# A change to a kernel

A Trainium2 kernel in Tile. Each change is traced through the code before it is run; then its result is given, and at the end why.

## The kernel

This version passes the check below.

~~~python
from contextlib import ExitStack
import concourse.bass as bass
import concourse.tile as tile
from concourse import mybir
from concourse.masks import make_identity
from concourse._compat import with_exitstack
F32 = mybir.dt.float32
U8 = mybir.dt.uint8
I32 = mybir.dt.int32
AF = mybir.ActivationFunctionType
OP = mybir.AluOpType
AX = mybir.AxisListType
P = 128
SLOPE = 0.2
EPS = 1e-5
TINY = 1e-37
HEADS = [8, 4, 1, 8]
SELF = [True, True, False, False]
ELU = [False, True, True, False]
BANK = 512
@with_exitstack
def kernel_body(ctx: ExitStack, tc: tile.TileContext, x, adjT, ws, avs, out):
    nc = tc.nc
    N, F = x.shape
    NT = (N + P - 1) // P
    KC = F // P
    NL = len(HEADS)
    HF = F // 2
    def rows(t):
        return min(P, N - t * P)
    def width(blks):
        return len(blks) * P
    def split(n):
        cuts = [(NT * i + n - 1) // n for i in range(n + 1)]
        return [list(range(a, b)) for a, b in zip(cuts, cuts[1:])]
    EARLY = 11
    CHUNKS = [split(2), split(2), split(6), split(2)]
    WMAX = max(len(b) for c in CHUNKS for b in c) * P
    const = ctx.enter_context(tc.tile_pool(name="const", bufs=1))
    wpool = ctx.enter_context(tc.tile_pool(name="wpool", bufs=1))
    vpool = ctx.enter_context(tc.tile_pool(name="vpool", bufs=NT + EARLY))
    cpool = ctx.enter_context(tc.tile_pool(name="cpool", bufs=2))
    xpool = ctx.enter_context(tc.tile_pool(name="xpool", bufs=15))
    apool = ctx.enter_context(tc.tile_pool(name="apool", bufs=3))
    mpool = ctx.enter_context(tc.tile_pool(name="mpool", bufs=4))
    epool = ctx.enter_context(tc.tile_pool(name="epool", bufs=4))
    work = ctx.enter_context(tc.tile_pool(name="work", bufs=2))
    small = ctx.enter_context(tc.tile_pool(name="small", bufs=4))
    dram = ctx.enter_context(tc.tile_pool(name="dram", bufs=1, space=bass.MemoryType.DRAM))
    ps_o = ctx.enter_context(tc.tile_pool(name="ps_o", bufs=5, space=bass.MemoryType.PSUM))
    ps_t = ctx.enter_context(tc.tile_pool(name="ps_t", bufs=1, space=bass.MemoryType.PSUM))
    ps_v = ctx.enter_context(tc.tile_pool(name="ps_v", bufs=1, space=bass.MemoryType.PSUM))
    ident = const.tile([P, P], F32, name="ident")
    make_identity(nc, ident)
    minus_half = const.tile([P, 1], F32, name="minus_half")
    nc.gpsimd.memset(minus_half, -0.5)
    ones = const.tile([P, 1], F32, name="ones")
    nc.gpsimd.memset(ones, 1.0)
    loops_d = [dram.tile([rows(t), NT * P], U8, name=f"loops_{t}") for t in range(NT)]
    plain_d = [dram.tile([rows(t), NT * P], U8, name=f"plain_{t}") for t in range(NT)]
    x_d = [[x[t * P:t * P + rows(t), :] for t in range(NT)]]
    for l in range(1, NL):
        x_d.append([dram.tile([rows(t), F], F32, name=f"x_{l}_{t}") for t in range(NT)])
    x_d.append([out[t * P:t * P + rows(t), :] for t in range(NT)])
    def first_mask(t, blks):
        p, c0, wd = rows(t), blks[0] * P, width(blks)
        a = epool.tile([P, WMAX], I32, name="a", tag="e")
        real = min(N - c0, wd)
        nc.sync.dma_start(a[:p, :real], adjT[t * P:t * P + p, c0:c0 + real])
        m = mpool.tile([P, WMAX], U8, name="m")
        nc.vector.tensor_scalar(m[:p, :real], a[:p, :real], 0.0, None, OP.is_gt)
        if real < wd:
            nc.gpsimd.memset(m[:p, real:wd], 1)
        if t in blks:
            d0 = t * P - c0
            dg = work.tile([P, P], U8, name="dg")
            nc.vector.tensor_copy(dg[:p, :p], m[:p, d0:d0 + p])
            loop = work.tile([P, P], F32, name="loop")
            nc.vector.tensor_tensor(loop[:p, :p], a[:p, d0:d0 + p], ident[:p, :p], OP.add)
            nc.vector.tensor_scalar(m[:p, d0:d0 + p], loop[:p, :p], 0.0, None, OP.is_gt)
            nc.sync.dma_start(plain_d[t][:, t * P:t * P + p], dg[:p, :p])
            if d0:
                nc.sync.dma_start(plain_d[t][:, c0:t * P], m[:p, :d0])
            if d0 + p < wd:
                nc.sync.dma_start(plain_d[t][:, t * P + p:c0 + wd], m[:p, d0 + p:wd])
        else:
            nc.sync.dma_start(plain_d[t][:, c0:c0 + wd], m[:p, :wd])
        nc.sync.dma_start(loops_d[t][:, c0:c0 + wd], m[:p, :wd])
        return m
    def load_mask(l, t, blks):
        p, c0, wd = rows(t), blks[0] * P, width(blks)
        m = mpool.tile([P, WMAX], U8, name="m")
        nc.sync.dma_start(m[:p, :wd], (loops_d if SELF[l] else plain_d)[t][:, c0:c0 + wd])
        return m
    class Layer:
        def __init__(self, l):
            self.l, self.H, self.D = l, HEADS[l], F // HEADS[l]
            H, D = self.H, self.D
            self.DV = D + 1 if H > 1 else D
            self.w = wpool.tile([P, KC, 2, HF + 8], F32, name="w")
            for s in range(2):
                nc.scalar.dma_start(self.w[:, :, s, :HF],
                                    ws[l][:, s * HF:(s + 1) * HF].rearrange("(k p) n -> p k n", p=P))
            for s in range(2):
                av = work.tile([P, F], F32, name="av", tag="xn")
                nc.scalar.dma_start(av, bass.AP(tensor=avs[l].tensor, offset=avs[l].offset + s * F,
                                                ap=[[0, P], [1, F]]))
                for k in range(KC):
                    prod = work.tile([P, F], F32, name="prod", tag="y")
                    nc.vector.tensor_mul(prod.rearrange("p (s n) -> p s n", s=2),
                                         self.w[:, k, :, :HF],
                                         av.rearrange("p (s n) -> p s n", s=2))
                    nc.vector.tensor_reduce(self.w[:, k, s, HF:HF + H],
                                            prod.rearrange("p (h d) -> p h d", d=D), AX.X, OP.add)
            self.ab = cpool.tile([P, NT, 2, 8], F32, name="ab")
            nc.gpsimd.memset(self.ab, 0.0)
            self.c = cpool.tile([P, NT, 8], F32, name="c")
            self.hs = cpool.tile([P, NT, KC], F32, name="hs")
            self.aT = dram.tile([NT * H, P], F32, name=f"aT_{l}")
            self.vs = [None] * NT
        def project(self, t, xt):
            l, H, D, p = self.l, self.H, self.D, rows(t)
            st = small.tile([P, nc.vector.BN_STATS_DIM], F32, name="st")
            nc.vector.bn_stats(st[:p], xt[:p])
            mv = small.tile([P, nc.vector.BN_AGGR_DIM], F32, name="mv")
            nc.vector.bn_aggr(mv[:p], st[:p])
            ve = small.tile([P, 1], F32, name="ve")
            nc.gpsimd.tensor_scalar_add(ve[:p], mv[:p, 1:2], EPS)
            rstd = small.tile([P, 1], F32, name="rstd")
            nc.gpsimd.tensor_tensor(rstd[:p], ve[:p], minus_half[:p], OP.pow)
            xn = work.tile([P, F], F32, name="xn")
            nc.vector.tensor_scalar(xn[:p], xt[:p], mv[:p, 0:1], rstd[:p], OP.subtract, OP.mult)
            pt = ps_t.tile([P, KC, P], F32, name="pt")
            for k in range(KC):
                nc.tensor.transpose(pt[:, k, :p], xn[:p, k * P:(k + 1) * P], ident[:p, :p])
            hT = work.tile([P, KC, P], F32, name="hT")
            nc.scalar.activation(hT[:, :, :p], pt[:, :, :p], AF.Relu)
            if not SELF[l]:
                nc.vector.tensor_reduce(self.hs[:, t, :], hT[:, :, :p], AX.X, OP.add)
            pv = ps_v.tile([P, 2, BANK], F32, name="pv")
            for s in range(2):
                for k in range(KC):
                    nc.tensor.matmul(pv[:p, s, :HF + H], hT[:, k, :p], self.w[:, k, s, :HF + H],
                                     start=(k == 0), stop=(k == KC - 1))
            nc.scalar.activation(self.c[:p, t, :H], pv[:p, 1, HF:HF + H], AF.Exp, scale=SLOPE)
            nc.scalar.activation(self.ab[:p, t, :, :H], pv[:p, :, HF:HF + H], AF.Exp, scale=1.0 - SLOPE)
            v = vpool.tile([P, 9 * 65], F32, name="v")
            if H == 1:
                nc.vector.tensor_scalar(v[:p, :F].rearrange("p (s n) -> p s n", s=2), pv[:p, :, :HF],
                                        self.c[:p, t, 0:1], None, OP.mult)
            else:
                vh = v[:p, :H * (D + 1)].rearrange("p (h d) -> p h d", h=H)
                nc.vector.tensor_tensor(
                    vh[:, :, :D].rearrange("p (s h) d -> p s h d", s=2),
                    pv[:p, :, :HF].rearrange("p s (h d) -> p s h d", d=D),
                    self.c[:p, t, :H].rearrange("p (s h) -> p s h", s=2).unsqueeze(3)
                    .to_broadcast([p, 2, H // 2, D]), OP.mult)
                nc.gpsimd.tensor_copy(vh[:, :, D], self.c[:p, t, :H])
                if H == 8:
                    nc.gpsimd.memset(v[:, H * (D + 1):], 0.0)
            self.vs[t] = v
        def targets(self, tiles):
            H = self.H
            n = len(tiles) * H
            flat = work.tile([P, P], F32, name="flat")
            nc.gpsimd.tensor_copy(flat[:, :n].rearrange("p (t h) -> p t h", h=H),
                                  self.ab[:, tiles[0]:tiles[-1] + 1, 0, :H])
            pt = ps_t.tile([P, KC, P], F32, name="pt")
            nc.tensor.transpose(pt[:n, 0, :], flat[:, :n], ident)
            aTs = work.tile([P, P], F32, name="aTs")
            nc.vector.tensor_copy(aTs[:n], pt[:n, 0, :])
            nc.sync.dma_start(self.aT[tiles[0] * H:tiles[0] * H + n, :], aTs[:n])
        def target_row(self, h, blks):
            a = apool.tile([P, WMAX], F32, name="arow")
            src = bass.AP(tensor=self.aT.tensor, offset=self.aT.offset + (blks[0] * self.H + h) * P,
                          ap=[[0, P], [self.H * P, len(blks)], [1, P]])
            nc.sync.dma_start(a[:, :len(blks) * P].rearrange("p (t n) -> p t n", n=P), src)
            return a
        def mean(self):
            hm = small.tile([P, KC], F32, name="hm")
            nc.vector.tensor_reduce(hm, self.hs.rearrange("p t k -> p k t"), AX.X, OP.add)
            nc.vector.tensor_scalar(hm, hm, 1.0 / N, None, OP.mult)
            pv = ps_v.tile([P, 2, BANK], F32, name="pv")
            for s in range(2):
                for k in range(KC):
                    nc.tensor.matmul(pv[:, s, :HF], hm[:, k:k + 1].to_broadcast([P, P]),
                                     self.w[:, k, s, :HF], start=(k == 0), stop=(k == KC - 1))
            mean = cpool.tile([P, F], F32, name="mean", bufs=1)
            nc.vector.tensor_copy(mean.rearrange("p (s n) -> p s n", s=2), pv[:, :, :HF])
            return mean
    def twice(ap, gap):
        return bass.AP(tensor=ap.tensor, offset=ap.offset,
                       ap=[list(ap.ap[0]), [gap, 2], list(ap.ap[-1])])
    def elu(y, r, wd):
        neg = work.tile([P, F], F32, name="neg", bufs=1)
        nc.vector.tensor_scalar_min(neg[:r, :wd], y[:r, :wd], 0.0)
        th = work.tile([P, F], F32, name="th", bufs=1)
        nc.scalar.activation(th[:r, :wd], neg[:r, :wd], AF.Tanh, scale=0.5)
        nc.scalar.activation(neg[:r, :wd], neg[:r, :wd], AF.Exp)
        nc.vector.scalar_tensor_tensor(th[:r, :wd], neg[:r, :wd], 1.0, th[:r, :wd], OP.add, OP.mult)
        nc.vector.scalar_tensor_tensor(y[:r, :wd], y[:r, :wd], 0.0, th[:r, :wd], OP.max, OP.add)
    def attend(L, blks, heads, per_bank, xs, us, mean, first):
        l, H, D, DV = L.l, L.H, L.D, L.DV
        wd = width(blks)
        arows = [L.target_row(h, blks) for h in heads]
        every = [(h, b) for h in heads for b in blks]
        slots = [every[i:i + per_bank] for i in range(0, len(every), per_bank)]
        po = [ps_o.tile([P, BANK], F32, name="po") for _ in slots]
        where = {hb: (o, i * DV) for o, s in zip(po, slots) for i, hb in enumerate(s)}
        acc = None
        if H == 1:
            acc = work.tile([P, 5 * P], F32, name="acc", bufs=1)
            nc.gpsimd.memset(acc[:, :wd], 0.0)
        for t in range(NT):
            p = rows(t)
            m = first_mask(t, blks) if first else load_mask(l, t, blks)
            for h, arow in zip(heads, arows):
                e = epool.tile([P, WMAX], F32, name="e")
                nc.scalar.activation(e[:p, :wd], arow[:p, :wd], AF.Relu, bias=-1.0,
                                     scale=L.ab[:p, t, 1, h:h + 1])
                nc.vector.scalar_tensor_tensor(e[:p, :wd], e[:p, :wd], 1.0, m[:p, :wd], OP.add, OP.mult)
                if acc is not None:
                    nc.vector.scalar_tensor_tensor(acc[:p, :wd], e[:p, :wd], L.c[:p, t, h:h + 1],
                                                   acc[:p, :wd], OP.mult, OP.add)
                for b in blks:
                    o, o0 = where[h, b]
                    e0 = (b - blks[0]) * P
                    dst, mov = o[:, o0:o0 + DV], L.vs[t][:p, h * DV:(h + 1) * DV]
                    if H == 8:
                        dst = twice(dst, per_bank * DV - o0)
                        mov = twice(mov, (H - h) * DV)
                    nc.tensor.matmul(dst, e[:p, e0:e0 + P], mov,
                                     start=(t == 0 and o0 == 0), stop=(t == NT - 1),
                                     skip_group_check=True)
        den1 = None
        if acc is not None:
            den1 = ps_v.tile([P, 2, BANK], F32, name="pv")
            for i, b in enumerate(blks):
                nc.tensor.matmul(den1[:, 0, i:i + 1], acc[:, i * P:(i + 1) * P], ones, start=(i == 0),
                                 stop=True, skip_group_check=True)
        for o, slot in zip(po, slots):
            n = len(slot)
            if den1 is not None:
                i0 = slot[0][1] - blks[0]
                den = den1[:, 0, i0:i0 + n]
            else:
                den = o[:, :n * DV].rearrange("p (b d) -> p b d", d=DV)[:, :, D]
            rden = small.tile([P, 8], F32, name="rden")
            if SELF[l]:
                nc.vector.reciprocal(rden[:, :n], den)
            else:
                for i, (h, b) in enumerate(slot):
                    if h == 0:
                        nc.vector.tensor_scalar(us[b][:rows(b)], den[:rows(b), i:i + 1], 0.0, None, OP.is_equal)
                nc.vector.tensor_scalar_max(rden[:, :n], den, TINY)
                nc.vector.reciprocal(rden[:, :n], rden[:, :n])
            for i, (h, b) in enumerate(slot):
                r = rows(b)
                xc = xs[b][:r, h * D:(h + 1) * D]
                num = o[:r, i * DV:i * DV + D]
                if ELU[l]:
                    y = work.tile([P, F], F32, name="y")
                    nc.vector.tensor_scalar(y[:r, :D], num, rden[:r, i:i + 1], None, OP.mult)
                    if not SELF[l]:
                        nc.vector.scalar_tensor_tensor(y[:r, :D], mean[:r, h * D:(h + 1) * D], us[b][:r],
                                                       y[:r, :D], OP.mult, OP.add)
                    elu(y, r, D)
                    nc.vector.tensor_add(xc, xc, y[:r, :D])
                else:
                    nc.vector.scalar_tensor_tensor(xc, num, rden[:r, i:i + 1], xc, OP.mult, OP.add)
    def load_x(l, t):
        xt = xpool.tile([P, F], F32, name="xt")
        nc.sync.dma_start(xt[:rows(t)], x_d[l][t])
        return xt
    L = Layer(0)
    for tiles in CHUNKS[0]:
        for t in tiles:
            L.project(t, load_x(0, t))
        L.targets(tiles)
    for l in range(NL):
        H = L.H
        nxt = Layer(l + 1) if l + 1 < NL else None
        mean = None if SELF[l] else L.mean()
        group = 2 if H == 8 else 1
        per_bank = BANK // L.DV - (1 if H == 8 else 0)
        late = []
        for ci, blks in enumerate(CHUNKS[l]):
            xs = {b: load_x(l, b) for b in blks}
            us = {b: small.tile([P, 1], F32, name="u", bufs=NT) for b in blks} if not SELF[l] else {}
            for h0 in range(0, H, group):
                attend(L, blks, range(h0, h0 + group), per_bank, xs, us, mean, l == 0 and h0 == 0)
            for b in blks:
                r = rows(b)
                if not SELF[l] and not ELU[l]:
                    nc.vector.scalar_tensor_tensor(xs[b][:r], mean[:r], us[b][:r], xs[b][:r], OP.mult, OP.add)
                nc.scalar.dma_start(x_d[l + 1][b], xs[b][:r])
                if nxt is not None and (b < EARLY or b in CHUNKS[l][-1]):
                    nxt.project(b, xs[b])
            if nxt is not None and (blks[-1] < EARLY or blks is CHUNKS[l][-1]):
                nxt.targets(blks)
            elif nxt is not None:
                late.append(blks)
        for blks in late:
            for b in blks:
                if b >= EARLY:
                    nxt.project(b, load_x(l + 1, b))
            nxt.targets(blks)
        L = nxt
def kernel(x, adj, L0_gnn_W, L0_gnn_a_src, L0_gnn_a_dst, L1_gnn_W, L1_gnn_a_l, L1_gnn_a_r, L2_gnn_W,
           L2_gnn_attn, L3_gnn_W, L3_gnn_a):
    import numpy as np
    import concourse.bacc as bacc
    from concourse.bass_utils import run_bass_kernel_spmd
    def pair(a, b):
        return np.ascontiguousarray(np.stack([np.asarray(a).reshape(-1), np.asarray(b).reshape(-1)]))
    W0, W3 = np.asarray(L0_gnn_W), np.asarray(L3_gnn_W)
    a2, a3 = np.asarray(L2_gnn_attn), np.asarray(L3_gnn_a)
    F, d3 = W0.shape[1], W3.shape[2]
    arrays = {
        "x": np.asarray(x),
        "adjT": np.ascontiguousarray(np.asarray(adj).T),
        "w0": np.ascontiguousarray(W0.T),
        "w1": np.asarray(L1_gnn_W),
        "w2": np.asarray(L2_gnn_W),
        "w3": np.ascontiguousarray(W3.transpose(1, 0, 2)).reshape(F, -1),
        "a0": pair(L0_gnn_a_src, L0_gnn_a_dst),
        "a1": pair(L1_gnn_a_l, L1_gnn_a_r),
        "a2": pair(a2[:F], a2[F:]),
        "a3": pair(a3[:, :d3], a3[:, d3:]),
    }
    arrays = {f"in_{k}": np.ascontiguousarray(v) for k, v in arrays.items()}
    nc = bacc.Bacc("TRN2", target_bir_lowering=False, num_devices=1)
    aps = {k: nc.dram_tensor(k, v.shape, mybir.dt.from_np(v.dtype), kind="ExternalInput").ap()
           for k, v in arrays.items()}
    out = nc.dram_tensor("out", arrays["in_x"].shape, F32, kind="ExternalOutput").ap()
    with tile.TileContext(nc) as tc:
        kernel_body(tc, aps["in_x"], aps["in_adjT"], [aps[f"in_w{l}"] for l in range(4)],
                              [aps[f"in_a{l}"] for l in range(4)], out)
    r = run_bass_kernel_spmd(nc, [arrays], core_ids=[0])
    return r.results[0]["out"]
~~~

## The check

Each version is built for the chip and then run in the instruction-level simulator with its race detector on. The run must end, and the outputs must be finite and agree with the reference within bounds. A version can fail by a data race, a semaphore race, a deadlock, NaN or inf, wrong values, a read of memory that it has not written, or a refusal by the build. The simulator fills memory that was never written with NaN and refuses most reads of bytes that still belong to an earlier tile. Tile gives a tile its slot at its first write; tiles of one tag take their slots in the order in which the code first writes them, while other ready work may be reordered; a deadlock over slots is found when the kernel is built.

## Change 1, to the kernel above

~~~diff
--- before.py
+++ after.py
@@ -2,6 +2,7 @@
 import concourse.bass as bass
 import concourse.tile as tile
 from concourse import mybir
+from concourse.ap import dram_disjoint_views
 from concourse.masks import make_identity
 from concourse._compat import with_exitstack
 F32 = mybir.dt.float32
@@ -18,10 +19,17 @@
 SELF = [True, True, False, False]
 ELU = [False, True, True, False]
 BANK = 512
+KMAX = 40
+SEGS = 16
+CAPS = [36, 25, 23, 22, 21, 21, 20, 20, 19, 19, 18, 18, 17, 17, 17, 16, 16, 15, 15, 15, 14, 14, 13, 13, 12, 11]
+BOOST = 4096.0
+FAR = -30000.0
+ROW = 528
+GROUP = 4
 @with_exitstack
-def kernel_body(ctx: ExitStack, tc: tile.TileContext, x, adjT, ws, avs, out):
+def tile_gat_dense(ctx: ExitStack, tc: tile.TileContext, x, adjT, ws, avs, out):
     nc = tc.nc
-    N, F = x.shape
+    N, F = adjT.shape[0], x.shape[1]
     NT = (N + P - 1) // P
     KC = F // P
     NL = len(HEADS)
@@ -43,7 +51,7 @@
     xpool = ctx.enter_context(tc.tile_pool(name="xpool", bufs=15))
     apool = ctx.enter_context(tc.tile_pool(name="apool", bufs=3))
     mpool = ctx.enter_context(tc.tile_pool(name="mpool", bufs=4))
-    epool = ctx.enter_context(tc.tile_pool(name="epool", bufs=4))
+    epool = ctx.enter_context(tc.tile_pool(name="epool", bufs=3))
     work = ctx.enter_context(tc.tile_pool(name="work", bufs=2))
     small = ctx.enter_context(tc.tile_pool(name="small", bufs=4))
     dram = ctx.enter_context(tc.tile_pool(name="dram", bufs=1, space=bass.MemoryType.DRAM))
@@ -306,6 +314,290 @@
                     nxt.project(b, load_x(l + 1, b))
             nxt.targets(blks)
         L = nxt
+class Weights:
+    def __init__(self, nc, pool, work, l, ws, avs):
+        F = ws[l].shape[0]
+        HF, KC = F // 2, F // P
+        self.l, self.H, self.D = l, HEADS[l], F // HEADS[l]
+        self.w = pool.tile([P, KC, 2, HF + 8], F32, name="w")
+        for s in range(2):
+            nc.scalar.dma_start(self.w[:, :, s, :HF],
+                                ws[l][:, s * HF:(s + 1) * HF].rearrange("(k p) n -> p k n", p=P))
+        for s in range(2):
+            av = work.tile([P, F], F32, name="av", tag="xn")
+            nc.scalar.dma_start(av, bass.AP(tensor=avs[l].tensor, offset=avs[l].offset + s * F,
+                                            ap=[[0, P], [1, F]]))
+            for k in range(KC):
+                prod = work.tile([P, F], F32, name="prod", tag="y")
+                nc.vector.tensor_mul(prod.rearrange("p (s n) -> p s n", s=2), self.w[:, k, :, :HF],
+                                     av.rearrange("p (s n) -> p s n", s=2))
+                nc.vector.tensor_reduce(self.w[:, k, s, HF:HF + self.H],
+                                        prod.rearrange("p (h d) -> p h d", d=self.D), AX.X, OP.add)
+def normed(nc, xt, small, work, half):
+    st = small.tile([P, nc.vector.BN_STATS_DIM], F32, name="st")
+    nc.vector.bn_stats(st, xt)
+    mv = small.tile([P, nc.vector.BN_AGGR_DIM], F32, name="mv")
+    nc.vector.bn_aggr(mv, st)
+    ve = small.tile([P, 1], F32, name="ve")
+    nc.vector.tensor_scalar_add(ve, mv[:, 1:2], EPS)
+    rstd = small.tile([P, 1], F32, name="rstd")
+    nc.gpsimd.tensor_tensor(rstd, ve, half, OP.pow)
+    xn = work.tile([P, xt.shape[1]], F32, name="xn")
+    nc.vector.tensor_scalar(xn, xt, mv[:, 0:1], rstd, OP.subtract, OP.mult)
+    return xn
+def projected(nc, W, xn, ident, ps_t, ps_v, work):
+    F = xn.shape[1]
+    HF, KC, H = F // 2, F // P, W.H
+    pt = ps_t.tile([P, KC, P], F32, name="pt")
+    for k in range(KC):
+        nc.tensor.transpose(pt[:, k, :], xn[:, k * P:(k + 1) * P], ident)
+    hT = work.tile([P, KC, P], F32, name="hT")
+    nc.scalar.activation(hT, pt, AF.Relu)
+    pv = ps_v.tile([P, 2, BANK], F32, name="pv")
+    for s in range(2):
+        for k in range(KC):
+            nc.tensor.matmul(pv[:, s, :HF + H], hT[:, k, :], W.w[:, k, s, :HF + H],
+                             start=(k == 0), stop=(k == KC - 1))
+    v = work.tile([P, ROW], F32, name="v")
+    nc.scalar.activation(v[:, :F].rearrange("p (s n) -> p s n", s=2), pv[:, :, :HF], AF.Copy)
+    nc.vector.tensor_copy(v[:, F:ROW].rearrange("p (s h) -> p s h", s=2)[:, :, :H], pv[:, :, HF:HF + H])
+    return v
+@with_exitstack
+def tile_gat_stack(ctx: ExitStack, tc: tile.TileContext, x, adj, adjT, ws, avs, out):
+    nc = tc.nc
+    NP, F = x.shape
+    N = adjT.shape[0]
+    NT = NP // P
+    NL = len(HEADS)
+    SEG = NP // SEGS
+    BINS = KMAX + 1
+    LIST = KMAX + 1
+    const = ctx.enter_context(tc.tile_pool(name="const", bufs=1))
+    dram = ctx.enter_context(tc.tile_pool(name="dram", bufs=1, space=bass.MemoryType.DRAM))
+    lists_d = dram.tile([NP, LIST], I32, name="lists")
+    lists_v = dram_disjoint_views(lists_d[:, :], NT)
+    tabs = [dram.tile([NP + 1, ROW], F32, name=f"tab{i}") for i in range(2)]
+    tabs_v = [dram_disjoint_views(t[:, :], NT) for t in tabs]
+    ident = const.tile([P, P], F32, name="ident")
+    make_identity(nc, ident)
+    half = const.tile([P, 1], F32, name="half")
+    nc.gpsimd.memset(half, -0.5)
+    idx = const.tile([P, NT, LIST], I32, name="idx")
+    bad = const.tile([1, 1], I32, name="bad")
+    with ExitStack() as c1:
+        once = c1.enter_context(tc.tile_pool(name="once", bufs=1))
+        wpool = c1.enter_context(tc.tile_pool(name="w0", bufs=1))
+        apool = c1.enter_context(tc.tile_pool(name="adj", bufs=2))
+        big = c1.enter_context(tc.tile_pool(name="big", bufs=3))
+        work = c1.enter_context(tc.tile_pool(name="work0", bufs=2))
+        small = c1.enter_context(tc.tile_pool(name="small0", bufs=4))
+        ps_t = c1.enter_context(tc.tile_pool(name="ps_t0", bufs=1, space=bass.MemoryType.PSUM))
+        ps_v = c1.enter_context(tc.tile_pool(name="ps_v0", bufs=1, space=bass.MemoryType.PSUM))
+        ps_n = c1.enter_context(tc.tile_pool(name="ps_n", bufs=4, space=bass.MemoryType.PSUM))
+        pad = once.tile([1, ROW], F32, name="pad")
+        nc.gpsimd.memset(pad[:, :F], 0.0)
+        nc.gpsimd.memset(pad[:, F:], FAR)
+        for t in tabs:
+            nc.sync.dma_start(t[NP:NP + 1, :], pad)
+        keys_i = apool.tile([P, NP], I32, name="a")
+        nc.gpsimd.iota(keys_i, [[-1, NP]], base=NP, channel_multiplier=0)
+        keys = once.tile([P, NP], F32, name="keys")
+        nc.vector.tensor_copy(keys, keys_i)
+        boost = once.tile([P, P], F32, name="boost")
+        nc.vector.tensor_scalar(boost, ident, BOOST, None, OP.mult)
+        top = once.tile([P, NT, KMAX], F32, name="top")
+        total = once.tile([P, NT], F32, name="total")
+        W = Weights(nc, wpool, work, 0, ws, avs)
+        for t in range(NT):
+            a = apool.tile([P, NP], I32, name="a")
+            nc.sync.dma_start(a, adj[t * P:(t + 1) * P, :])
+            key = apool.tile([P, NP], F32, name="key")
+            nc.vector.scalar_tensor_tensor(key, a, 0.0, keys, OP.is_gt, OP.mult, accum_out=total[:, t:t + 1])
+            dg = key[:, t * P:(t + 1) * P]
+            nc.vector.tensor_add(dg, dg, boost)
+            cand = small.tile([P, SEGS * 8], F32, name="cand")
+            for g in range(SEGS):
+                nc.vector.max(cand[:, g * 8:(g + 1) * 8], key[:, g * SEG:(g + 1) * SEG])
+            for r in range(0, KMAX, 8):
+                nc.vector.max(top[:, t, r:r + 8], cand)
+                if r + 8 < KMAX:
+                    nc.vector.match_replace(cand, top[:, t, r:r + 8], cand, -1.0)
+            xt = work.tile([P, F], F32, name="xt")
+            nc.scalar.dma_start(xt, x[t * P:(t + 1) * P, :])
+            v = projected(nc, W, normed(nc, xt, small, work, half), ident, ps_t, ps_v, work)
+            nc.sync.dma_start(tabs_v[0][t][t * P:(t + 1) * P, :], v)
+        flat = top.rearrange("p t k -> p (t k)")
+        nc.vector.tensor_scalar(flat, flat, 0.0, None, OP.max)
+        deg = small.tile([P, NT], F32, name="deg", bufs=1)
+        cap = big.tile([P, NT * BINS], F32, name="b")
+        nc.vector.tensor_scalar(cap[:, :NT * KMAX], flat, 0.0, None, OP.is_gt)
+        nc.vector.tensor_reduce(deg, cap[:, :NT * KMAX].rearrange("p (t k) -> p t k", k=KMAX), AX.X, OP.add)
+        held = small.tile([P, NT], F32, name="held", bufs=1)
+        nc.vector.tensor_reduce(held, top, AX.X, OP.add)
+        nc.vector.tensor_scalar(top[:, :, 0], top[:, :, 0], -BOOST, None, OP.add)
+        lists = once.tile([P, NT, LIST], I32, name="lists_s")
+        nc.vector.tensor_scalar(lists[:, :, :KMAX], top, -1.0, float(NP), OP.mult, OP.add)
+        nc.gpsimd.iota(lists[:, :, KMAX], [[P, NT]], base=0, channel_multiplier=1)
+        wrong = small.tile([P, 3], F32, name="wrong", bufs=1)
+        m1 = small.tile([P, NT], F32, name="m1", bufs=1)
+        nc.vector.scalar_tensor_tensor(m1, held, -BOOST, total, OP.add, OP.not_equal)
+        nc.vector.tensor_reduce(wrong[:, 0:1], m1, AX.X, OP.add)
+        own = small.tile([P, NT], F32, name="own", bufs=1)
+        nc.vector.tensor_copy(own, lists[:, :, KMAX])
+        first = small.tile([P, NT], F32, name="first", bufs=1)
+        nc.vector.tensor_copy(first, lists[:, :, 0])
+        nc.vector.scalar_tensor_tensor(own, own, float(N) - 0.5, own, OP.is_gt, OP.add)
+        nc.vector.tensor_tensor(m1, own, first, OP.not_equal)
+        nc.vector.tensor_reduce(wrong[:, 1:2], m1, AX.X, OP.add)
+        bins = small.tile([P, BINS], F32, name="bins", bufs=1)
+        bins_i = small.tile([P, BINS], I32, name="bins_i", bufs=1)
+        nc.gpsimd.iota(bins_i, [[-1, BINS]], base=KMAX, channel_multiplier=0)
+        nc.vector.tensor_copy(bins, bins_i)
+        BT = BINS * NT
+        o = big.tile([P, BT], F32, name="b")
+        nc.vector.tensor_tensor(o.rearrange("p (b t) -> p b t", t=NT),
+                                deg.unsqueeze(1).to_broadcast([P, BINS, NT]),
+                                bins.unsqueeze(2).to_broadcast([P, BINS, NT]), OP.is_equal)
+        upper = once.tile([P, P], F32, name="upper")
+        nc.gpsimd.memset(upper, 1.0)
+        nc.gpsimd.affine_select(upper, upper, [[1, P]], OP.is_gt, 0.0, base=0, channel_multiplier=-1)
+        ones = once.tile([P, P], F32, name="ones")
+        nc.gpsimd.memset(ones, 1.0)
+        before = once.tile([P, BT], F32, name="before")
+        run = [once.tile([P, BT + 1], F32, name=f"run{i}") for i in range(2)]
+        nc.vector.memset(run[0][:, 0:1], 0.0)
+        for c0 in range(0, BT, BANK):
+            c1_ = min(BT, c0 + BANK)
+            pn = ps_n.tile([P, BANK], F32, name="pn")
+            nc.tensor.matmul(pn[:, :c1_ - c0], upper, o[:, c0:c1_], start=True, stop=True)
+            nc.vector.tensor_copy(before[:, c0:c1_], pn[:, :c1_ - c0])
+            pn = ps_n.tile([P, BANK], F32, name="pn")
+            nc.tensor.matmul(pn[:, :c1_ - c0], ones, o[:, c0:c1_], start=True, stop=True)
+            nc.scalar.activation(run[0][:, 1 + c0:1 + c1_], pn[:, :c1_ - c0], AF.Copy)
+        step, at = 1, 0
+        while step < BT:
+            src, dst = run[at], run[1 - at]
+            nc.gpsimd.tensor_copy(dst[:, :step], src[:, :step])
+            nc.vector.tensor_add(dst[:, step:BT], src[:, step:BT], src[:, :BT - step])
+            step, at = 2 * step, 1 - at
+        nc.vector.tensor_add(before, before, run[at][:, :BT])
+        nc.vector.tensor_mul(before, before, o)
+        rank = small.tile([P, NT], F32, name="rank", bufs=1)
+        nc.vector.tensor_reduce(rank, before.rearrange("p (b t) -> p t b", t=NT), AX.X, OP.add)
+        rank_i = once.tile([P, NT], I32, name="rank_i")
+        nc.vector.tensor_copy(rank_i, rank)
+        for t in range(NT):
+            nc.gpsimd.indirect_dma_start(
+                out=lists_v[t], out_offset=bass.IndirectOffsetOnAxis(ap=rank_i[:, t:t + 1], axis=0),
+                in_=lists[:, t, :], in_offset=None)
+        nc.sync.dma_start(idx, lists_d.rearrange("(t p) k -> p t k", p=P))
+        limit = big.tile([P, NT * BINS], F32, name="b")
+        limit = limit[:, :NT * KMAX].rearrange("p (t k) -> p t k", k=KMAX)
+        nc.gpsimd.memset(limit, 0.0)
+        for t in range(NT):
+            nc.gpsimd.memset(limit[:, t, CAPS[t]:], 1.0)
+        over = big.tile([P, NT * BINS], F32, name="b")
+        over = over[:, :NT * KMAX].rearrange("p (t k) -> p t k", k=KMAX)
+        nc.vector.scalar_tensor_tensor(over, idx[:, :, :KMAX], NP - 0.5, limit, OP.is_lt, OP.mult)
+        nc.vector.tensor_reduce(wrong[:, 2:3], over, AX.XY, OP.add)
+        pn = ps_n.tile([P, BANK], F32, name="pn")
+        nc.tensor.matmul(pn[0:1, :3], ones[:, 0:1], wrong, start=True, stop=True)
+        worst = small.tile([1, 1], F32, name="worst", bufs=1)
+        nc.vector.tensor_reduce(worst, pn[0:1, :3], AX.X, OP.max)
+        nc.vector.tensor_copy(bad, worst)
+    with tc.If(nc.values_load(bad[0:1, 0:1]) > 0) as cond:
+        tile_gat_dense(tc, x[:N, :], adjT, ws, avs, out)
+    with cond.Else():
+        tile_gat_lists(tc, x, ws, avs, out, ident, half, idx, tabs, tabs_v)
+@with_exitstack
+def tile_gat_lists(ctx: ExitStack, tc: tile.TileContext, x, ws, avs, out, ident, half, idx, tabs, tabs_v):
+    nc = tc.nc
+    NP, F = x.shape
+    NT = NP // P
+    NL = len(HEADS)
+    xpool = ctx.enter_context(tc.tile_pool(name="xpool", bufs=1))
+    wpool = ctx.enter_context(tc.tile_pool(name="wpool", bufs=2))
+    gpool = ctx.enter_context(tc.tile_pool(name="gpool", bufs=10))
+    spool = ctx.enter_context(tc.tile_pool(name="spool", bufs=3))
+    work = ctx.enter_context(tc.tile_pool(name="work", bufs=2))
+    small = ctx.enter_context(tc.tile_pool(name="small", bufs=4))
+    ps_o = ctx.enter_context(tc.tile_pool(name="ps_o", bufs=3, space=bass.MemoryType.PSUM))
+    ps_t = ctx.enter_context(tc.tile_pool(name="ps_t", bufs=2, space=bass.MemoryType.PSUM))
+    ps_v = ctx.enter_context(tc.tile_pool(name="ps_v", bufs=1, space=bass.MemoryType.PSUM))
+    xs = [xpool.tile([P, F], F32, name=f"x{t}") for t in range(NT)]
+    ids = [idx[:, t, KMAX:KMAX + 1] for t in range(NT)]
+    def gather(out_, table, which):
+        nc.gpsimd.indirect_dma_start(out=out_, out_offset=None, in_=table,
+                                     in_offset=bass.IndirectOffsetOnAxis(ap=which, axis=0))
+    def fetch(l, t):
+        groups = []
+        for k0 in range(0, CAPS[t], GROUP):
+            g = gpool.tile([P, GROUP, ROW], F32, name="g")
+            n = min(GROUP, CAPS[t] - k0)
+            for q in range(n):
+                gather(g[:, q, :], tabs[l % 2], idx[:, t, k0 + q:k0 + q + 1])
+            groups.append((k0, n, g))
+        return groups
+    def elu(y):
+        neg = work.tile([P, F], F32, name="neg", bufs=1)
+        nc.vector.tensor_scalar_min(neg, y, 0.0)
+        th = work.tile([P, F], F32, name="th", bufs=1)
+        nc.scalar.activation(th, neg, AF.Tanh, scale=0.5)
+        nc.scalar.activation(neg, neg, AF.Exp)
+        nc.vector.scalar_tensor_tensor(th, neg, 1.0, th, OP.add, OP.mult)
+        nc.vector.scalar_tensor_tensor(y, y, 0.0, th, OP.max, OP.add)
+    def attend(l, t, groups):
+        H, D, K = HEADS[l], F // HEADS[l], CAPS[t]
+        s = small.tile([P, 8], F32, name="s")
+        nc.vector.tensor_copy(s[:, :H], groups[0][2][:, 0, F:F + H])
+        wt = spool.tile([P, KMAX, 8], F32, name="wt")
+        po = ps_o.tile([P, BANK], F32, name="po")
+        for k0, n, g in groups:
+            z = small.tile([P, GROUP, 8], F32, name="z")
+            nc.vector.tensor_tensor(z[:, :n, :H], g[:, :n, F + 8:F + 8 + H],
+                                    s[:, :H].unsqueeze(1).to_broadcast([P, n, H]), OP.add)
+            nc.vector.scalar_tensor_tensor(z[:, :n, :H], z[:, :n, :H], SLOPE, z[:, :n, :H], OP.mult, OP.max)
+            w = wt[:, k0:k0 + n, :H]
+            nc.scalar.activation(w, z[:, :n, :H], AF.Exp)
+            if H == 1:
+                for q in range(n):
+                    nc.scalar.activation(g[:, q, :F], g[:, q, :F], AF.Copy, scale=wt[:, k0 + q, 0:1])
+            else:
+                v = g[:, :n, :F].rearrange("p k (h d) -> p k h d", h=H)
+                nc.vector.tensor_tensor(v, v, w.unsqueeze(3).to_broadcast([P, n, H, D]), OP.mult)
+            for q in range(n):
+                nc.tensor.matmul(po, ident, g[:, q, :F], start=(k0 + q == 0), stop=(k0 + q == K - 1))
+        den = small.tile([P, 8], F32, name="den")
+        nc.vector.tensor_reduce(den[:, :H], wt[:, :K, :H].rearrange("p k h -> p h k"), AX.X, OP.add)
+        nc.vector.tensor_scalar_max(den[:, :H], den[:, :H], TINY)
+        nc.vector.reciprocal(den[:, :H], den[:, :H])
+        y = work.tile([P, F], F32, name="y")
+        nc.vector.tensor_tensor(y.rearrange("p (h d) -> p h d", h=H), po.rearrange("p (h d) -> p h d", h=H),
+                                den[:, :H].unsqueeze(2).to_broadcast([P, H, D]), OP.mult)
+        if ELU[l]:
+            elu(y)
+        nc.vector.tensor_add(xs[t], xs[t], y)
+    def finish(l, t, W):
+        if W is None:
+            nc.gpsimd.indirect_dma_start(out=out_v[t], out_offset=bass.IndirectOffsetOnAxis(ap=ids[t], axis=0),
+                                         in_=xs[t], in_offset=None)
+            return
+        v = projected(nc, W, normed(nc, xs[t], small, work, half), ident, ps_t, ps_v, work)
+        nc.gpsimd.indirect_dma_start(out=tabs_v[(l + 1) % 2][t],
+                                     out_offset=bass.IndirectOffsetOnAxis(ap=ids[t], axis=0),
+                                     in_=v, in_offset=None)
+    out_v = dram_disjoint_views(out, NT)
+    for l in range(NL):
+        W = Weights(nc, wpool, work, l + 1, ws, avs) if l + 1 < NL else None
+        if l == 0:
+            gather(xs[0], x, ids[0])
+        ahead = fetch(l, 0)
+        for t in range(NT):
+            if l == 0 and t + 1 < NT:
+                gather(xs[t + 1], x, ids[t + 1])
+            now, ahead = ahead, fetch(l, t + 1) if t + 1 < NT else None
+            attend(l, t, now)
+            finish(l, t, W)
 def kernel(x, adj, L0_gnn_W, L0_gnn_a_src, L0_gnn_a_dst, L1_gnn_W, L1_gnn_a_l, L1_gnn_a_r, L2_gnn_W,
            L2_gnn_attn, L3_gnn_W, L3_gnn_a):
     import numpy as np
@@ -316,8 +608,11 @@
     W0, W3 = np.asarray(L0_gnn_W), np.asarray(L3_gnn_W)
     a2, a3 = np.asarray(L2_gnn_attn), np.asarray(L3_gnn_a)
     F, d3 = W0.shape[1], W3.shape[2]
+    N = np.asarray(x).shape[0]
+    pad = -N % P
     arrays = {
-        "x": np.asarray(x),
+        "x": np.pad(np.asarray(x), ((0, pad), (0, 0))),
+        "adj": np.pad(np.asarray(adj), ((0, pad), (0, pad))),
         "adjT": np.ascontiguousarray(np.asarray(adj).T),
         "w0": np.ascontiguousarray(W0.T),
         "w1": np.asarray(L1_gnn_W),
@@ -334,7 +629,7 @@
            for k, v in arrays.items()}
     out = nc.dram_tensor("out", arrays["in_x"].shape, F32, kind="ExternalOutput").ap()
     with tile.TileContext(nc) as tc:
-        kernel_body(tc, aps["in_x"], aps["in_adjT"], [aps[f"in_w{l}"] for l in range(4)],
-                              [aps[f"in_a{l}"] for l in range(4)], out)
+        tile_gat_stack(tc, aps["in_x"], aps["in_adj"], aps["in_adjT"], [aps[f"in_w{l}"] for l in range(4)],
+                       [aps[f"in_a{l}"] for l in range(4)], out)
     r = run_bass_kernel_spmd(nc, [arrays], core_ids=[0])
-    return r.results[0]["out"]
+    return r.results[0]["out"][:N]
~~~

### Trace

1. The diff, hunk by hunk.
- Import: `dram_disjoint_views`.
- Constants: `KMAX` 40, `SEGS` 16, `CAPS` (26 entries), `BOOST`, `FAR`, `ROW` 528, `GROUP` 4.
- `kernel_body` becomes `tile_gat_dense`; N comes from `adjT`.
- `epool` bufs 4 to 3 (tag "e").
- New helpers `Weights`, `normed`, `projected` (tile `v` [P, 528], PSUM `pt`, `pv`).
- `tile_gat_stack`: DRAM `lists`, `tab0`, `tab1` and their views, SBUF `idx`, `bad`, tags "a", "key", "b", PSUM `pn`, a `tc.If` on `bad`.
- `tile_gat_lists`: tag "g" with 10 slots, PSUM `po` 3, `pt` 2, `pv` 1, indirect gathers and scatters.
- Host: x and adj padded to NP; output cut to `[:N]`.

2. Shapes. The matmul of `g[:, q, :F]` into the whole of `po` [P, BANK] gives F = 512, so HF = 256, KC = 4. N is not printed. `CAPS` has 26 entries, which suggests NT = 26, NP = 3328, SEG = 208, BT = 41·26 = 1066. `BOOST` 4096 exceeds NP, so the diagonal key is the largest of its row.

3. `epool` at 3. In `first_mask` tile `a` is released after the mask is formed; each `e` is released after its matmuls. Group 2 needs one `a` and then two `e` in write order, with no holder waiting on a later tile. No slot cycle.

4. `projected`, tile `v`. Writers: `v[:, :F]` by the ScalarE copy, then `v[:, F:ROW].rearrange("p (s h) -> p s h", s=2)[:, :, :H]`. Columns 512..519 are s = 0, 520..527 are s = 1. With H = 8 all 16 columns are written. In `tile_gat_stack` the weights are layer 0, H = 8, so `nc.sync.dma_start(tabs_v[0][t][t*P:(t+1)*P, :], v)` reads 528 written columns.

5. The same helper in `finish`. For l = 0 the weights are `Weights(..., l + 1, ...)`, H = HEADS[1] = 4. Written: 512..515 and 520..523. Not written: 516..519 and 524..527. For l = 1, H = 1: only 512 and 520. The next line is `indirect_dma_start(out=tabs_v[...][t], ..., in_=v, ...)`, which reads the whole tile. Does anything write the gap under the name `v`? No memset of `v` stands in `projected` or `finish`; the passing dense code slices `v` per head instead. `work` in `tile_gat_lists` is a fresh pool, so at l = 0, t = 0 the 32 bytes per partition are either unwritten or belong to a tile of the closed `c1` pools. The pools `once`, `w0`, `adj`, `big` held about 150 KiB from the same start, with `xpool` 52 KiB, `wpool` 16.5 KiB, `gpool` 82.5 KiB and `spool` 3.75 KiB placed before `work`. Earlier tiles' bytes are likely there. That read is refused if the lists branch runs. The arithmetic never uses those columns: `attend` reads `F:F + H` and `F + 8:F + 8 + H`.

6. Does the lists branch run? It needs `bad` = 0. `keys[j] = NP - j`; `total` sums keys before the boost; `held - BOOST` equals `total` only if all neighbours fit 8 per segment and 40 in all. `first` is NP − (top0 − BOOST): with a self edge at i it equals i, without one it equals NP. `own` becomes `(own > N − 0.5) + own`, so a real node needs a self edge. A pad row has no edge, top0 = 4096, `first` = NP, while `own` = id + 1. These agree only for id = NP − 1. With one pad row (N = 3327) the test passes; with more it sends the run to the dense path. The form of the line fits exactly one pad row, and `CAPS` looks fitted to the sorted degrees. The input is not printed, so the branch is probable, not certain. With self edges on every node the `SELF` distinction and the `mean` term vanish, which agrees with their absence in the lists path.

7. First reads in the prologue. `cap[:, :NT*KMAX]` is written and read on the same range. `top` is filled in five rounds of 8 per t. `lists` gets `:KMAX` from VectorE and column `KMAX` from `iota`. The scan: `run[0]` column 0 by memset, 1..1066 by three chunks (0, 512, 1024..1066). Step 1 writes `dst[:, :1]` and `dst[:, 1:BT]`; reads stop at BT, so the unwritten `run[1][:, BT]` is never read. Last step 1024 < 1066 writes 1024..1065. `wrong` columns 0, 1, 2 are written before the matmul. Tag "b" takes `cap`, `o`, `limit`, `over`: the fourth reuses the slot of `cap`, released after `deg`.

8. Rank. `upper` keeps entries with column > partition, so `before` counts earlier partitions in the same (bin, tile); the shifted prefix sum counts earlier columns. Ranks form a permutation of 0..NP−1, so the scatters write disjoint rows, as the Trainium skill, "DMA: Bandwidth & Descriptors", requires of indices in one scatter. Every row of `lists` is written.

9. Ordering through the views. `nc.sync.dma_start(idx, lists_d.rearrange(...))` reads `lists_d`, while the 26 scatters wrote `lists_v[t]`. Likewise `gather(..., tabs[l % 2], ...)` reads what `tabs_v` wrote. That page states that a DMA reading another's output needs its completion wait, whatever the queue. Whether Tile links a view to its parent lies in `dram_disjoint_views`, which is not printed. A race here is possible and would come before step 5; the printed lines do not decide it. For layer 1 to 0 reuse: layer l gathers `tabs[l % 2]` and scatters the other table, so no table is read and written in one layer.

10. Slots of "g". t = 0 takes 9 groups (36/4), and `fetch(l, 1)` asks for 7 more with 10 slots. The eleventh needs group 0 released, which needs `attend(l, 0)` on VectorE, ScalarE and TensorE. Those need only tile 0's gathers, issued earlier on GpSimd. `xs[0]` and `xs[1]` are gathered before. The GpSimd `pow` of `finish(l, 0)` follows `fetch(l, 1)`, whose waits depend on `attend(l, 0)` alone. At a layer boundary `fetch(l+1, 0)` follows the last `finish`. No cycle.

11. Space and legality. PSUM: prologue 1 + 2 + 4 = 7 banks; lists 3 + 2 + 2 = 7; dense 5 + 1 + 2 = 8 after `c1` closes. `po` [P, 512] fills one bank, `start` on the first neighbour only. Lists SBUF: 154.75 KiB plus about 22 KiB of `work` and 5 KiB of `const`, under 208 KiB. The dense path gains `idx` (4264 bytes) and a second `ident`, and loses one "e" slot of 13·128·4 = 6656 bytes: a net fall. GpSimd touches no PSUM operand. Each VectorE instruction reads at most one PSUM tensor. `pv` is read by ScalarE and VectorE in the same banks, which Tile serialises within a tile.

12. Weighing. A refusal at the build (`values_load`, `tc.If`, `accum_out` on an int32 input) is not shown by any printed line. The view ordering of step 9 is undecided. The read of `v` in step 5 is certain on every schedule once the lists branch is taken, first at l = 0, t = 0, columns 516..519. If those bytes were merely NaN-filled, the DMA might carry them harmlessly and the run could pass. The forecast is a refused read of unwritten or foreign bytes in the scatter of `v`.

Verdict before the run: it reads memory that it has not written, or goes out of bounds (chance of passing: 22 in 100).

### Result

The version read memory that it had not written, or went out of bounds.

~~~text
RuntimeError: Attempt to read data for sbuf tensor v_28974 (id: 4084) accessed memory that's partially uninitialized
~~~

## Trying a fix

Step 5 found this: the tensor `v` in the message is the [P, 528] tile of `projected`, partially uninitialized because H = 4 leaves columns 516..519 and 524..527 unwritten, and H = 1 leaves fourteen. The scatter in `finish` reads them. The suffix 28974 and id 4084 name no line.

~~~diff
--- before.py
+++ after.py
@@ -360,4 +360,6 @@
                              start=(k == 0), stop=(k == KC - 1))
     v = work.tile([P, ROW], F32, name="v")
+    if H < 8:
+        nc.vector.memset(v[:, F:ROW], 0.0)
     nc.scalar.activation(v[:, :F].rearrange("p (s n) -> p s n", s=2), pv[:, :, :HF], AF.Copy)
     nc.vector.tensor_copy(v[:, F:ROW].rearrange("p (s h) -> p s h", s=2)[:, :, :H], pv[:, :, HF:HF + H])
~~~

The memset writes columns 512..527 before the copy of the scores, so both scatters read 528 written columns, and the gathers get full table rows. Tile orders the overlapping writes; no tile, slot or byte of space is added. The gap columns enter no arithmetic. The remaining risk is a second fault in the lists branch: the ordering through the views of step 9, which the refused read may have hidden. Chance of passing: 82 in 100.

The patched version passed the check.

The run confirms step 5: with the two added lines the version passes; it was not run on a chip. The patch cures the fault and gives up nothing of the change. "so both scatters read 528 written columns" holds of the scatters into `tabs_v` for H = 4 and H = 1; the other scatter that `finish` writes out, into `out_v`, reads `xs[t]` and not `v`. The run reported no race over the views of step 9.

## Why change 1 failed

The rule comes from the message and the code: a DMA's read of a partly uninitialised SBUF range is refused, whether or not the bytes are used later.

The dense kernel's own `v` escaped because its matmuls read only the written per-head slices, and for H == 8 it clears the tail with `memset(v[:, H * (D + 1):], 0.0)`. By the code, only the checker objects to the gap in the new `v`. Not run on a chip.

The trace in hindsight. Step 5 decided it. Its "about 150 KiB" for `once`, `w0`, `adj`, `big` is false: with NT = 26 they total 38392 + 8448 + 53248 + 12792 = 112880 bytes, about 110 KiB. The message reports uninitialised bytes, not "Earlier tiles' bytes". Step 11's "about 22 KiB of `work`" is 20608 bytes, about 20 KiB.

Steps 2 and 6 rested on a guessed N; the lists branch ran, since the two added lines act only on the calls of `projected` in that branch and they removed the failure. Step 12's doubt is settled: the DMA read of unwritten bytes is refused, and the build accepted the kernel. Step 9 rested on the unprinted `dram_disjoint_views`; the patched version keeps those views and no race was reported, which settles nothing about the chip.

To carry over. When a helper fills a fixed-width tile through a slice that depends on a parameter such as `:H`, list the written columns for every value that the callers pass, and compare them with the columns that each later instruction or DMA reads.
